# A change to a kernel

A Trainium2 kernel in Tile for eight cores. Each change is traced through the code before it is run; then its result is given, and at the end why.

## The inputs

From the reference program:

~~~python
kernel_name = 'mk_adaln_d1_jaxref_r4_e1a56e'
~~~

The reference program's inputs, by name, type and shape, before any split over the cores:

~~~text
L0_attn_x: bfloat16 [4, 2048, 256]
L0_attn_w_qkv: bfloat16 [256, 768]
L0_attn_w_proj: bfloat16 [256, 256]
L0_attn_b_proj: bfloat16 [256]
L0_ffn_gate_w: bfloat16 [8, 256]
L0_ffn_w_gate: bfloat16 [8, 256, 352]
L0_ffn_w_up: bfloat16 [8, 256, 352]
L0_ffn_w_down: bfloat16 [8, 352, 256]
L0_ffn_sw_gate: bfloat16 [256, 704]
L0_ffn_sw_up: bfloat16 [256, 704]
L0_ffn_sw_down: bfloat16 [704, 256]
L0_c: bfloat16 [4, 256]
L0_wmod: bfloat16 [256, 1536]
~~~

## The kernel

This version passes the check below.

~~~python
import numpy as np
import concourse.bass as bass
import concourse.tile as tile
from concourse import mybir
BF = mybir.dt.bfloat16
F32 = mybir.dt.float32
I32 = mybir.dt.int32
A = mybir.ActivationFunctionType
OP = mybir.AluOpType
AX = mybir.AxisListType
S, D, H, HD = 2048, 256, 16, 16
E, F, FS = 8, 352, 704
NF = 28
EF = E * F
EPS = 1e-5
SAFE = 60.0
def input_shard_spec():
    b = ("core_a", "core_b")
    return {"L0_attn_x": (b, None, None), "L0_c": (b, None)}
def _tables():
    import ml_dtypes
    bf = ml_dtypes.bfloat16
    inv = 1.0 / 10000.0 ** (np.arange(0, HD, 2, dtype=np.float32) / HD)
    p = np.arange(128)
    ropek = np.zeros((2, 128, 16, 3, 8), np.float32)
    ropeq = np.zeros((2, 128, 8, 3, 8), np.float32)
    mask = np.zeros((2, 128, 64), np.float32)
    nmask = np.zeros((2, 128, 2, 4, 128), np.float32)
    for c in range(2):
        for b in range(16):
            own = p < 64
            pos = 128 * b + 2 * (p % 64) + np.where(own, c, 1 - c)
            a = pos[:, None].astype(np.float32) * inv[None]
            ropek[c, :, b, 0], ropek[c, :, b, 1], ropek[c, :, b, 2] = np.cos(a), np.sin(a), -np.sin(a)
        for i in range(8):
            a = (256 * i + 2 * p + c)[:, None].astype(np.float32) * inv[None]
            ropeq[c, :, i, 0], ropeq[c, :, i, 1], ropeq[c, :, i, 2] = np.cos(a), np.sin(a), -np.sin(a)
        kpos = 2 * (p % 64) + np.where(p < 64, c, 1 - c)
        qpos = 2 * np.arange(64) + c
        mask[c] = np.where(kpos[:, None] <= qpos[None, :], 3e38, 0.0)
        for t in range(2):
            for b in range(4):
                qp = 256 * t + 2 * p + c
                nmask[c, :, t, b] = np.where(128 * b + kpos[None, :] <= qp[:, None], 0.0, -1e30)
    ropeq *= 0.25
    ident = np.eye(128, dtype=np.float32)
    tri = np.zeros((128, 8, 8), np.float32)
    for e in range(8):
        tri[:, e, :e] = 1.0
    return dict(
        ropek=ropek.reshape(2, 128, -1).astype(bf),
        ropeq=ropeq.reshape(2, 128, -1).astype(bf),
        mask=mask.astype(bf),
        nmask=nmask.reshape(2, 128, -1).astype(bf),
        identb=ident.astype(bf),
        identf=ident,
        tri=tri.reshape(128, 64),
    )
def kernel(tc, ins, outs):
    nc = tc.nc
    out = outs[0]
    T = {k: nc.inline_tensor(v, name=f"tbl_{k}") for k, v in _tables().items()}
    x, cvec, wmod_d = ins["L0_attn_x"], ins["L0_c"], ins["L0_wmod"]
    par = nc.sync.partition_id() % 2
    cdram = nc.dram_tensor("cdram", [5, 8, 256], BF)
    from contextlib import ExitStack
    with ExitStack() as st:
        con = st.enter_context(tc.sbuf_pool(name="con", bufs=1))
        wk = st.enter_context(tc.sbuf_pool(name="wk", bufs=2))
        ppool = st.enter_context(tc.sbuf_pool(name="pp", bufs=4))
        ps = st.enter_context(tc.psum_pool(name="ps", bufs=1))
        ET = mybir.EngineType
        GROUPS = [(0, 1), (2, 3), (4, 5), (6,), (7,)]
        pending = []
        def drain(keep=0):
            while len(pending) > keep:
                pending.pop(0)()
        def work(shape, dt=F32, name="work"):
            drain(2)
            return ps.tile(shape, dt, name=name, tag="work", bufs=3)
        identb = con.tile([128, 128], BF, name="identb")
        identf = con.tile([128, 128], F32, name="identf")
        xo = con.tile([128, 8, D], BF, name="xo")
        xt = con.tile([128, 8, D], BF, name="xt")
        xv = x[:, :, :].rearrange("o (i p two) d -> two p (o i) d", p=128, two=2)
        other = 1 - par
        def load_x(G):
            nc.sync.dma_start(out=xo[:, 2 * G:2 * G + 2, :], in_=xv[bass.ds(par, 1), :, 2 * G:2 * G + 2, :].squeeze(0))
            nc.sync.dma_start(out=xt[:, 2 * G:2 * G + 2, :], in_=xv[bass.ds(other, 1), :, 2 * G:2 * G + 2, :].squeeze(0))
        cT = con.tile([128, 2], BF, name="cT")
        wmod = con.tile([128, 2, 6 * D], BF, name="wmod", tag="wm")
        wmv = wmod_d[:, :].rearrange("(k p) n -> p k n", p=128)
        wqkv = con.tile([128, 2, 768], BF, name="wqkv")
        ropek = con.tile([128, 16, 3, 8], BF, name="ropek")
        ropeq = con.tile([128, 8, 3, 8], BF, name="ropeq")
        mask = con.tile([128, 64], BF, name="mask")
        nmask = con.tile([128, 2, 512], BF, name="nmask")
        kmax = con.tile([128, 1], F32, name="kmax")
        wproj = con.tile([128, 2, D], BF, name="wproj")
        bproj = con.tile([128, D], BF, name="bproj")
        gatew = con.tile([8, D], BF, name="gatew")
        tri = con.tile([128, 8, 8], F32, name="tri")
        wg = con.tile([128, 2, NF * 128], BF, name="wg")
        wu = con.tile([128, 2, NF * 128], BF, name="wu")
        wd = con.tile([128, NF, D], BF, name="wd")
        mhalf = con.tile([128, 4], F32, name="mhalf")
        th = con.tile([128, 2], F32, name="th")
        sc = con.tile([128, 2], BF, name="sc")
        modv = con.tile([128, 8], F32, name="modv")
        def load_early():
            load_x(0)
            with nc.allow_non_contiguous_dma(reason="256 elements"):
                nc.scalar.dma_start(out=cT[:], in_=cvec[0, :].rearrange("(k p) -> p k", p=128))
            nc.scalar.dma_start(out=wmod[:, :, 0:512], in_=wmv[:, :, 0:512])
            nc.scalar.dma_start(out=identb[:], in_=T["identb"][:, :])
            nc.scalar.dma_start(out=identf[:], in_=T["identf"][:, :])
            nc.sync.dma_start(out=wqkv[:], in_=ins["L0_attn_w_qkv"][:, :].rearrange("(k p) n -> p k n", p=128))
            nc.sync.dma_start(out=ropek[:].rearrange("p a b c -> p (a b c)"), in_=T["ropek"][bass.ds(par, 1), :, :].squeeze(0))
            nc.sync.dma_start(out=ropeq[:].rearrange("p a b c -> p (a b c)"), in_=T["ropeq"][bass.ds(par, 1), :, :].squeeze(0))
            nc.sync.dma_start(out=mask[:], in_=T["mask"][bass.ds(par, 1), :, :].squeeze(0))
            load_x(1)
            nc.sync.dma_start(out=wmod[:, :, 512:], in_=wmv[:, :, 512:])
            for G in range(2, 4):
                load_x(G)
            nc.sync.dma_start(out=nmask[:].rearrange("p a b -> p (a b)"), in_=T["nmask"][bass.ds(par, 1), :, :].squeeze(0))
            nc.sync.dma_start(out=wproj[:], in_=ins["L0_attn_w_proj"][:, :].rearrange("(k p) n -> p k n", p=128))
            nc.sync.dma_start(out=bproj[:], in_=ins["L0_attn_b_proj"][:].unsqueeze(0).to_broadcast([128, D]))
            nc.sync.dma_start(out=gatew[:], in_=ins["L0_ffn_gate_w"][:, :])
            nc.sync.dma_start(out=tri[:].rearrange("p a b -> p (a b)"), in_=T["tri"][:, :])
            for w, en, sn in ((wg, "L0_ffn_w_gate", "L0_ffn_sw_gate"), (wu, "L0_ffn_w_up", "L0_ffn_sw_up")):
                nc.sync.dma_start(out=w[:, :, EF:EF + FS], in_=ins[sn][:, :].rearrange("(k p) f -> p k f", p=128))
                for k in range(2):
                    nc.sync.dma_start(
                        out=w[:, k, 0:EF].rearrange("p (e f) -> p e f", e=E),
                        in_=ins[en][:, k * 128:(k + 1) * 128, :].rearrange("e p f -> p e f"),
                    )
            nc.sync.dma_start(
                out=wd[:, 0:22, :], in_=ins["L0_ffn_w_down"][:, :, :].rearrange("e f d -> (e f) d").rearrange("(t p) d -> p t d", p=128)
            )
            nc.sync.dma_start(out=wd[:, 22:27, :], in_=ins["L0_ffn_sw_down"][0:640, :].rearrange("(t p) d -> p t d", p=128))
            nc.sync.dma_start(out=wd[0:64, 27, :], in_=ins["L0_ffn_sw_down"][640:704, :])
        def mod_cols(dst, blocks):
            pm = work([128, 512], name="pm")
            for n, blk in enumerate(blocks):
                for k in range(2):
                    nc.tensor.matmul(pm[:, n:n + 1], lhsT=wmod[:, k, blk * 128:(blk + 1) * 128], rhs=sc[:, k:k + 1],
                                     start=(n == 0 and k == 0), stop=(k == 1), skip_group_check=True)
            nc.vector.tensor_copy(modv[:, dst:dst + 2], pm[:, 0:2])
            nc.vector.tensor_scalar_add(modv[:, dst + 2:dst + 4], pm[:, 2:4], 1.0)
        def mod_first():
            nc.scalar.activation(th[:], cT[:], A.Tanh, scale=0.5)
            nc.vector.tensor_scalar(out=th[:], in0=th[:], scalar1=0.5, scalar2=0.5, op0=OP.mult, op1=OP.add)
            nc.vector.tensor_tensor(out=sc[:], in0=th[:], in1=cT[:], op=OP.mult)
            mod_cols(0, (0, 1, 2, 3))
        qpad = [con.tile([128, 2, H, 32], BF, name=f"qpad{G}") for G in range(2)]
        kpad = [con.tile([128, 4, H, 32], BF, name=f"kpad{G}") for G in range(2)]
        KT = con.tile([128, 4, S], BF, name="KT")
        QT = con.tile([128, 4, 1024], BF, name="QT")
        V = [con.tile([128, 4, H, 32], BF, name=f"V{G}") for G in range(4)]
        def vpad(G):
            nc.gpsimd.memset(V[G][:, :, :, 16:32], 0.0)
            nc.gpsimd.memset(V[G][:, :, :, 16:17], 1.0)
        preps, posts, bulk = [], [], []
        def pads(G):
            nc.gpsimd.memset(kpad[G][:, :, :, 16:32], 0.0)
            nc.gpsimd.memset(kpad[G][:, :, :, 16:17], 1.0)
            nc.gpsimd.memset(qpad[G][:, :, :, 16:32], 0.0)
        gab = con.tile([128, 2, D], F32, name="gab")
        bg = con.tile([128, D], F32, name="bg")
        gT = con.tile([128, 2, 8], F32, name="gT")
        def setup2():
            mod_cols(4, (6, 7, 8, 9))
            yield 250
            pg = work([128, 2, D], name="pg")
            for k in range(2):
                for n, blk in enumerate((2, 5)):
                    nc.tensor.matmul(pg[:, n, :], lhsT=sc[:, k:k + 1].to_broadcast([128, 128]), rhs=wmod[:, k, blk * D:(blk + 1) * D],
                                     start=(n == 0 and k == 0), stop=(k == 1), skip_group_check=True)
            sgn = wk.tile([128, 2, D], F32, name="sgn", tag="f2k", bufs=3)
            mag = wk.tile([128, 2, D], F32, name="mag", tag="f2k", bufs=3)
            nc.vector.tensor_scalar(out=sgn[:], in0=pg[:], scalar1=0.0, scalar2=2.0, op0=OP.is_ge, op1=OP.mult)
            nc.vector.tensor_scalar_mul(mag[:], pg[:], -1.0)
            nc.vector.tensor_tensor(out=mag[:], in0=mag[:], in1=pg[:], op=OP.max)
            yield 500
            nc.vector.tensor_scalar_max(mag[:], mag[:], 0.25)
            nc.vector.scalar_tensor_tensor(out=gab[:], in0=sgn[:], scalar=-1.0, in1=mag[:], op0=OP.add, op1=OP.mult)
            nc.vector.tensor_scalar_mul(gab[:, 1, :], gab[:, 1, :], 0.5)
            yield 260
            for k in range(2):
                nc.gpsimd.tensor_tensor(out=wproj[:, k, :], in0=wproj[:, k, :], in1=gab[:, 0, :], op=OP.mult)
            yield 260
            nc.gpsimd.tensor_tensor(out=bg[:], in0=bproj[:], in1=gab[:, 0, :], op=OP.mult)
            yield 260
            for G in (2, 3):
                vpad(G)
                yield 260
            pgt = work([128, 2, 8], BF, name="pgt")
            for k in range(2):
                nc.tensor.transpose(pgt[:, k, :], gatew[:, k * 128:(k + 1) * 128], identb[0:8, 0:8])
            nc.vector.tensor_copy(gT[:], pgt[:])
            yield 100
        def ln_stats(tiles, tag):
            n = len(tiles)
            mv = wk.tile([128, n, 2], F32, name=f"mv_{tag}")
            for j, t in enumerate(tiles):
                s6 = wk.tile([128, 6], F32, name=f"s6_{tag}", bufs=4)
                nc.vector.bn_stats(s6[:], t)
                nc.vector.bn_aggr(mv[:, j, :], s6[:])
            rs = wk.tile([128, n], F32, name=f"rs_{tag}")
            nc.vector.tensor_scalar_add(rs[:], mv[:, :, 1], EPS)
            nc.gpsimd.tensor_tensor(out=rs[:], in0=rs[:], in1=mhalf[:, 0:n], op=OP.pow)
            return mv, rs
        def prep(G):
            act = G < 2
            srcs = [xo[:, 2 * G, :], xo[:, 2 * G + 1, :], xt[:, 2 * G, :], xt[:, 2 * G + 1, :]]
            if G == 0:
                mod_first()
            mv, rs = ln_stats(srcs, "a")
            xn = wk.tile([128, 4, D], BF, name="xn", tag="xn")
            yield 0
            for j in range(4):
                nc.vector.tensor_scalar(out=xn[:, j, :], in0=srcs[j], scalar1=mv[:, j, 0:1], scalar2=rs[:, j:j + 1], op0=OP.subtract, op1=OP.mult)
            yield 0
            hT = wk.tile([128, 2, 4, 128], BF, name="hT", bufs=1)
            for k in range(2):
                pt = work([128, 4, 128], BF, name="pt")
                for j in range(4):
                    nc.tensor.transpose(pt[:, j, :], xn[:, j, k * 128:(k + 1) * 128], identb[:])
                for par_ in range(2):
                    o_ = hT[:, k, :, par_ * 64:(par_ + 1) * 64]
                    i_ = pt[:, 2 * par_:2 * par_ + 2, :].rearrange("p i (a r) -> p (i a) r", a=2)
                    if par_ and act:
                        nc.scalar.activation(o_, i_, A.Identity, scale=modv[:, 2 + k:3 + k], bias=modv[:, k:k + 1])
                    else:
                        nc.vector.tensor_scalar(out=o_, in0=i_, scalar1=modv[:, 2 + k:3 + k], scalar2=modv[:, k:k + 1], op0=OP.mult, op1=OP.add)
                yield 300
            hTo = wk.tile([128, 2, 256], BF, name="hTo", bufs=1)
            nc.vector.tensor_copy(hTo[:].rearrange("p k (b r) -> p k b r", r=64), hT[:, :, :, 0:64])
            sqk = wk.tile([128, 4, H, 16], BF, name="sqk", tag="xn")
            sqq = wk.tile([128, 2, H, 16], BF, name="sqq", bufs=1)
            def rope(dst, ps_, tab, sq):
                if act:
                    raw = wk.tile([128, 256], BF, name="raw", bufs=3)
                    nc.scalar.copy(raw[:], ps_)
                    nc.scalar.activation(sq, ps_.rearrange("p (h d) -> p h d", h=H), A.Square)
                    ps_ = raw[:]
                src = ps_.rearrange("p (h t d) -> p h t d", h=H, t=2)
                t1 = wk.tile([128, H, 2, 8], BF, name="t1")
                t2 = wk.tile([128, H, 2, 8], BF, name="t2")
                nc.vector.tensor_tensor(out=t1[:].rearrange("p h t d -> p (h t) d"), in0=src.rearrange("p h t d -> p (h t) d"),
                                        in1=tab[:, 0:1, :].to_broadcast([128, 2 * H, 8]), op=OP.mult)
                nc.vector.tensor_tensor(out=t2[:, :, 0, :], in0=src[:, :, 1, :], in1=tab[:, 2:3, :].to_broadcast([128, H, 8]), op=OP.mult)
                nc.vector.tensor_tensor(out=t2[:, :, 1, :], in0=src[:, :, 0, :], in1=tab[:, 1:2, :].to_broadcast([128, H, 8]), op=OP.mult)
                nc.gpsimd.tensor_tensor(out=dst, in0=t1[:].rearrange("p h t d -> p h (t d)"), in1=t2[:].rearrange("p h t d -> p h (t d)"), op=OP.add)
            for b in range(4):
                pk = work([128, 512], name="pk")
                for k in range(2):
                    nc.tensor.matmul(pk[:], lhsT=hT[:, k, b, :], rhs=wqkv[:, k, 256:768], start=(k == 0), stop=(k == 1))
                rope(kpad[G % 2][:, b, :, 0:16], pk[:, 0:256], ropek[:, 4 * G + b, :, :], sqk[:, b])
                if act:
                    nc.scalar.copy(V[G][:, b, :, 0:16], pk[:, 256:512].rearrange("p (h d) -> p h d", h=H))
                else:
                    nc.vector.tensor_copy(V[G][:, b, :, 0:16], pk[:, 256:512].rearrange("p (h d) -> p h d", h=H))
                yield 430
            for t in range(2):
                pq = work([128, 256], name="pq")
                for k in range(2):
                    nc.tensor.matmul(pq[:], lhsT=hTo[:, k, t * 128:(t + 1) * 128], rhs=wqkv[:, k, 0:256], start=(k == 0), stop=(k == 1))
                rope(qpad[G % 2][:, t, :, 0:16], pq[:], ropeq[:, 2 * G + t, :, :], sqq[:, t])
                yield 220
            if not act:
                kp, qp = kpad[G % 2], qpad[G % 2]
                nc.gpsimd.tensor_tensor(out=sqk[:], in0=kp[:, :, :, 0:16], in1=kp[:, :, :, 0:16], op=OP.mult)
                nc.gpsimd.tensor_tensor(out=sqq[:], in0=qp[:, :, :, 0:16], in1=qp[:, :, :, 0:16], op=OP.mult)
            for b2 in range(2):
                pt = work([128, 4, 256], BF, name="ptk")
                for g in range(4):
                    for b in range(2):
                        nc.tensor.transpose(pt[:, g, b * 128:(b + 1) * 128], kpad[G % 2][:, 2 * b2 + b, 4 * g:4 * g + 4, :].rearrange("p h d -> p (h d)"), identb[:])
                d_ = KT[:, :, G * 512 + b2 * 256:G * 512 + (b2 + 1) * 256]
                if act and b2:
                    nc.scalar.copy(d_, pt[:])
                else:
                    nc.vector.tensor_copy(d_, pt[:])
                yield 430
            nrm = wk.tile([128, 6, H], F32, name="nrm", bufs=1)
            mxs = wk.tile([128, 1], F32, name="mxs")
            nc.vector.tensor_reduce(out=nrm[:, 0:4, :], in_=sqk[:], axis=AX.X, op=OP.add)
            pt = work([128, 4, 256], BF, name="ptq")
            for g in range(4):
                for t in range(2):
                    nc.tensor.transpose(pt[:, g, t * 128:(t + 1) * 128], qpad[G % 2][:, t, 4 * g:4 * g + 4, :].rearrange("p h d -> p (h d)"), identb[:])
            nc.vector.tensor_copy(QT[:, :, G * 256:(G + 1) * 256], pt[:])
            nc.vector.tensor_reduce(out=nrm[:, 4:6, :], in_=sqq[:], axis=AX.X, op=OP.add)
            if not act:
                nc.vector.tensor_scalar_mul(nrm[:, 4:6, :], nrm[:, 4:6, :], 16.0)
            nc.vector.tensor_reduce(out=mxs[:], in_=nrm[:].rearrange("p b h -> p (b h)"), axis=AX.X, op=OP.max)
            if G:
                nc.vector.tensor_tensor(out=mxs[:], in0=mxs[:], in1=kmax[:], op=OP.max)
            nc.vector.tensor_copy(kmax[:], mxs[:])
            yield 430
            pm = work([1, 128], name="pmx")
            nc.tensor.transpose(pm[:], mxs[:], identf[:])
            m2 = wk.tile([1, 1], F32, name="m2")
            nc.vector.tensor_reduce(out=m2[:], in_=pm[:], axis=AX.X, op=OP.max)
            fl = wk.tile([1, 1], I32, name="fl")
            nc.vector.tensor_scalar(out=fl[:], in0=m2[:], scalar1=4 * SAFE, scalar2=None, op0=OP.is_gt)
            yield 60
            flag = nc.values_load(fl[0:1, 0:1], engines=(ET.PE, ET.DVE), min_val=0, max_val=1)
            drain()
            with tc.If(flag > 0):
                shift(G)
        def shift(G):
            qp = qpad[G % 2]
            m = wk.tile([128, 2, H, 4], F32, name="rmax", bufs=1)
            for t in range(2):
                for g in range(4):
                    for c in range(G + 1):
                        s_ = [ps.tile([128, 512], F32, name="s", tag="s", bufs=4) for _ in range(4)]
                        for j in range(4):
                            nc.tensor.matmul(s_[j][:], lhsT=QT[32 * j:32 * j + 32, g, (2 * G + t) * 128:(2 * G + t + 1) * 128],
                                             rhs=KT[32 * j:32 * j + 32, g, c * 512:(c + 1) * 512], start=True, stop=True)
                            if c == G:
                                nc.vector.tensor_tensor(out=s_[j][:], in0=s_[j][:], in1=nmask[:, t, :], op=OP.add)
                            nc.vector.tensor_reduce(out=m[:, t, 4 * g + j, c:c + 1], in_=s_[j][:], axis=AX.X, op=OP.max)
            mr = wk.tile([128, 2 * H], F32, name="mr", bufs=1)
            nc.vector.tensor_reduce(out=mr[:], in_=m[:, :, :, 0:G + 1].rearrange("p t h c -> p (t h) c"), axis=AX.X, op=OP.max)
            for t in range(2):
                nc.vector.tensor_scalar_mul(qp[:, t, :, 16], mr[:, t * H:(t + 1) * H], -1.0)
            pt = work([128, 4, 256], BF, name="ptq")
            for g in range(4):
                for t in range(2):
                    nc.tensor.transpose(pt[:, g, t * 128:(t + 1) * 128], qp[:, t, 4 * g:4 * g + 4, :].rearrange("p h d -> p (h d)"), identb[:])
            nc.vector.tensor_copy(QT[:, :, G * 256:(G + 1) * 256], pt[:])
            nc.vector.memset(qp[:, :, :, 16:17], 0.0)
        def units(grp):
            tiles = GROUPS[grp]
            G = tiles[0] // 2
            nt = len(tiles)
            Q0 = tiles[0] * 128
            O = wk.tile([128, 2, D], BF, name="O")
            res = []
            def pair(gp):
                env = {}
                def score(s, g, c0, blk, q0, n):
                    for j in range(4):
                        nc.tensor.matmul(s[j][:, c0:c0 + n], lhsT=KT[32 * j:32 * j + 32, g, blk * 128:(blk + 1) * 128],
                                         rhs=QT[32 * j:32 * j + 32, g, q0:q0 + n], start=True, stop=True, skip_group_check=True)
                def banks():
                    return [ps.tile([128, 512], F32, name="s", tag="s", bufs=4) for _ in range(4)]
                def av_blocks(P, parts):
                    if "av" not in env:
                        env["av"] = ps.tile([128, 2, 256], F32, name="av", tag="av", bufs=1)
                        env["seen"] = set()
                    for g, c0, blk, q, n in parts:
                        for j in range(4):
                            nc.tensor.matmul(env["av"][32 * j:32 * j + 32, g % 2, q:q + n], lhsT=V[blk // 4][:, blk % 4, 4 * g + j, :],
                                             rhs=P[:, j, c0:c0 + n], start=j not in env["seen"], stop=False, skip_group_check=True)
                            env["seen"].add(j)
                def full(parts):
                    d = {}
                    n = nt * 128
                    def qk():
                        d["s"] = banks()
                        for i, (g, blk) in enumerate(parts):
                            score(d["s"], g, i * n, blk, Q0, n)
                        d["P"] = ppool.tile([128, 4, 512], BF, name="P")
                    def ex(j):
                        nc.scalar.activation(d["P"][:, j, :], d["s"][j][:], A.Exp)
                    def av():
                        av_blocks(d["P"], [(g, i * n, blk, 0, n) for i, (g, blk) in enumerate(parts)])
                    return qk, ex, None, av
                def mul_mask(v):
                    m = mask[:].unsqueeze(1).unsqueeze(1).to_broadcast([128, v.shape[1], v.shape[2], 64])
                    nc.vector.tensor_tensor(out=v, in0=v, in1=m, op=OP.min)
                def diag1(g):
                    d = {}
                    def qk():
                        d["s"] = s = banks()
                        score(s, g, 0, 4 * G + 1, Q0 + 64, 192)
                        score(s, g, 192, 4 * G, Q0, 256)
                        d["P"] = ppool.tile([128, 4, 512], BF, name="P")
                    def ex(j):
                        nc.scalar.activation(d["P"][:, j, 0:448], d["s"][j][:, 0:448], A.Exp)
                    def fix():
                        mul_mask(d["P"][:, :, 0:384].rearrange("p j (b c) -> p j b c", b=2)[:, :, :, 0:64])
                    def av():
                        av_blocks(d["P"], [(g, 0, 4 * G + 1, 64, 192), (g, 192, 4 * G, 0, 256)])
                    return qk, ex, fix, av
                def diag2(ti, q):
                    d = {}
                    A_ = 2 * ti
                    def qk():
                        d["s"] = s = banks()
                        for g in (0, 1):
                            score(s, 2 * gp + g, 192 * g, A_ + 1, ti * 128 + 64, 64)
                            score(s, 2 * gp + g, 192 * g + 64, A_, ti * 128, 128)
                        d["P"] = ppool.tile([128, 4, 512], BF, name="P")
                    def ex(j):
                        nc.scalar.activation(d["P"][:, j, 0:384], d["s"][j][:, 0:384], A.Exp)
                    def fix():
                        for g in (0, 1):
                            mul_mask(d["P"][:, :, 192 * g:192 * g + 128].rearrange("p j (b c) -> p j b c", b=2))
                    def av():
                        av_blocks(d["P"], [z for g in (0, 1) for z in ((2 * gp + g, 192 * g, A_ + 1, q + 64, 64), (2 * gp + g, 192 * g + 64, A_, q, 128))])
                        N = nt * 128
                        oT = wk.tile([128, 2, 256], BF, name="oT")
                        nc.vector.tensor_copy(oT[:, :, 0:N], env["av"][:, :, 0:N])
                        def norm():
                            pn = work([128, 2, 2, 4, 32], BF, name="pn")
                            for t in range(nt):
                                for g in (0, 1):
                                    nc.tensor.transpose(pn[:, t, g, :, :].rearrange("p h d -> p (h d)"), oT[:, g, t * 128:(t + 1) * 128], identb[:])
                            rec = wk.tile([128, 2, 8, 1], F32, name="rec")
                            pv = pn[:].rearrange("p t g h d -> p t (g h) d")
                            nc.vector.reciprocal(rec[:, 0:nt], pv[:, 0:nt, :, 16:17])
                            nc.vector.tensor_tensor(out=O[:, 0:nt, 128 * gp:128 * gp + 128].rearrange("p t (h d) -> p t h d", h=8),
                                                    in0=pv[:, 0:nt, :, 0:16], in1=rec[:, 0:nt].to_broadcast([128, nt, 8, 16]), op=OP.mult)
                            yield 250
                        posts.append(norm())
                    return qk, ex, fix, av
                g0, g1 = 2 * gp, 2 * gp + 1
                if nt == 2:
                    for g in (g0, g1):
                        for u in range(2 * G):
                            res.append(full([(g, 2 * u), (g, 2 * u + 1)]))
                    res.append(diag1(g0))
                    res.append(diag1(g1))
                    res.append(diag2(tiles[1], 128))
                else:
                    nb = 2 * tiles[0]
                    for g in (g0, g1):
                        for u in range(nb // 4):
                            res.append(full([(g, 4 * u + i) for i in range(4)]))
                    if nb % 4:
                        res.append(full([(g, nb - 2 + i) for g in (g0, g1) for i in range(2)]))
                    res.append(diag2(tiles[0], 0))
            pair(0)
            pair(1)
            return O, res
        sink = {}
        def post(grp, O):
            tiles = GROUPS[grp]
            nt = len(tiles)
            N = nt * 128
            last = grp == len(GROUPS) - 1
            OT = wk.tile([128, 2, 256], BF, name="OT")
            pt = work([128, 2, 256], BF, name="po")
            for k in range(2):
                for t in range(nt):
                    nc.tensor.transpose(pt[:, k, t * 128:(t + 1) * 128], O[:, t, k * 128:(k + 1) * 128], identb[:])
            nc.vector.tensor_copy(OT[:, :, 0:N], pt[:, :, 0:N])
            xb = wk.tile([128, 2, D], F32, name="xb", bufs=1)
            for t in range(nt):
                nc.gpsimd.tensor_tensor(out=xb[:, t, :], in0=xo[:, tiles[t], :], in1=bg[:], op=OP.add)
            yield 250
            pp_ = work([128, 2, 256], name="pp")
            for t in range(nt):
                for k in range(2):
                    nc.tensor.matmul(pp_[:, t, :], lhsT=OT[:, k, t * 128:(t + 1) * 128], rhs=wproj[:, k, :], start=(t == 0 and k == 0), stop=(k == 1), skip_group_check=True)
            x1 = wk.tile([128, 2, D], F32, name="x1")
            nc.vector.tensor_tensor(out=x1[:, 0:nt], in0=pp_[:, 0:nt], in1=xb[:, 0:nt], op=OP.add)
            mv, rs = ln_stats([x1[:, t, :] for t in range(nt)], f"b{nt}")
            yield 430
            xn = wk.tile([128, 2, D], F32, name="xn2", tag="f2k", bufs=3)
            for t in range(nt):
                nc.vector.tensor_scalar(out=xn[:, t, :], in0=x1[:, t, :], scalar1=mv[:, t, 0:1], scalar2=rs[:, t:t + 1], op0=OP.subtract, op1=OP.mult)
            yield 0
            pt = work([128, 2, 256], name="px")
            for k in range(2):
                for t in range(nt):
                    nc.tensor.transpose(pt[:, k, t * 128:(t + 1) * 128], xn[:, t, k * 128:(k + 1) * 128], identf[:])
            h32 = wk.tile([128, 2, 256], F32, name="h32", tag="f2k", bufs=3)
            hb = wk.tile([128, 2, 256], BF, name="hb")
            for k in range(2):
                nc.vector.tensor_scalar(out=h32[:, k, 0:N], in0=pt[:, k, 0:N], scalar1=modv[:, 6 + k:7 + k], scalar2=modv[:, 4 + k:5 + k], op0=OP.mult, op1=OP.add)
            if last:
                nc.vector.tensor_copy(hb[:, :, 0:N], h32[:, :, 0:N])
            else:
                nc.gpsimd.tensor_copy(hb[:, :, 0:N], h32[:, :, 0:N])
            sink[grp] = d = dict(x1=x1, hb=hb)
            yield 430
            pl = work([128, 2, 8], name="pl")
            for t in range(nt):
                for k in range(2):
                    nc.tensor.matmul(pl[:, t, :], lhsT=h32[:, k, t * 128:(t + 1) * 128], rhs=gT[:, k, :], start=(t == 0 and k == 0), stop=(k == 1), skip_group_check=True)
            mx = wk.tile([128, 2], F32, name="mx")[:, 0:nt]
            nc.vector.tensor_reduce(out=mx, in_=pl[:, 0:nt], axis=AX.X, op=OP.max)
            lg = wk.tile([128, 2, 8], F32, name="lg")[:, 0:nt]
            nc.vector.tensor_tensor(out=lg, in0=pl[:, 0:nt], in1=mx.unsqueeze(2).to_broadcast([128, nt, 8]), op=OP.subtract)
            yield 100
            nc.scalar.activation(lg, lg, A.Exp)
            sm = wk.tile([128, 2], F32, name="sm")[:, 0:nt]
            nc.vector.tensor_reduce(out=sm, in_=lg, axis=AX.X, op=OP.add)
            nc.vector.reciprocal(sm, sm)
            pr = wk.tile([128, 2, 8], F32, name="pr")[:, 0:nt]
            nc.vector.tensor_tensor(out=pr, in0=lg, in1=sm.unsqueeze(2).to_broadcast([128, nt, 8]), op=OP.mult)
            cnt = wk.tile([128, 2, 8], F32, name="cnt")[:, 0:nt]
            gt = wk.tile([128, 2, 8, 8], F32, name="gt", bufs=1)[:, 0:nt]
            eq = wk.tile([128, 2, 8, 8], F32, name="eq", bufs=1)[:, 0:nt]
            oth = pr.unsqueeze(2).to_broadcast([128, nt, 8, 8])
            me = pr.unsqueeze(3).to_broadcast([128, nt, 8, 8])
            nc.vector.tensor_tensor(out=gt, in0=oth, in1=me, op=OP.is_gt)
            nc.vector.tensor_tensor(out=eq, in0=oth, in1=me, op=OP.is_equal)
            nc.vector.tensor_tensor(out=eq, in0=eq, in1=tri[:].unsqueeze(1).to_broadcast([128, nt, 8, 8]), op=OP.mult)
            nc.vector.tensor_tensor(out=gt, in0=gt, in1=eq, op=OP.add)
            nc.vector.tensor_reduce(out=cnt, in_=gt, axis=AX.X, op=OP.add)
            yield 0
            cw = wk.tile([128, 2, 8], F32, name="cw")
            nc.vector.scalar_tensor_tensor(out=cw[:, 0:nt], in0=cnt, scalar=1.5, in1=pr, op0=OP.is_lt, op1=OP.mult)
            nc.vector.tensor_reduce(out=sm, in_=cw[:, 0:nt], axis=AX.X, op=OP.add)
            nc.vector.tensor_scalar(out=sm, in0=sm, scalar1=1e-20, scalar2=0.4, op0=OP.add, op1=OP.mult)
            nc.vector.reciprocal(sm, sm)
            nc.vector.tensor_tensor(out=cw[:, 0:nt], in0=cw[:, 0:nt], in1=sm.unsqueeze(2).to_broadcast([128, nt, 8]), op=OP.mult)
            yield 0
            pc = work([8, 256], name="pc")
            for t in range(nt):
                nc.tensor.transpose(pc[:, t * 128:(t + 1) * 128], cw[:, t, :], identf[:])
            cb = wk.tile([8, 256], BF, name="cb")
            nc.vector.tensor_copy(cb[:, 0:N], pc[:, 0:N])
            yield 150
            Cb = wk.tile([128, E, 256], BF, name="Cb", bufs=1)
            if last:
                for e4 in range(2):
                    pb = work([128, 4, 128], name="pb")
                    for i in range(4):
                        e = 4 * e4 + i
                        nc.tensor.matmul(pb[:, i, :], lhsT=identb[0:8, e:e + 1].to_broadcast([8, 128]), rhs=cb[:, 0:N], start=(i == 0), stop=True, skip_group_check=True)
                    nc.scalar.copy(Cb[:, 4 * e4:4 * e4 + 4, 0:N], pb[:])
                    yield 220
            else:
                nc.sync.dma_start(out=cdram[grp, :, 0:N], in_=cb[:, 0:N])
                nc.sync.dma_start(out=Cb[:, :, 0:N], in_=cdram[grp, :, 0:N].unsqueeze(0).to_broadcast([128, E, N]))
            d["Cb"] = Cb
            if not last:
                bulk.append(ffn(grp))
        hF = con.tile([128, NF, 256], BF, name="hF")
        hs = con.tile([128, E, 2, 256], BF, name="hs")
        FORD = list(range(22, 28)) + list(range(22))
        def batches(nt):
            if nt == 2:
                return [(f,) for f in FORD]
            return [(22, 23), (24, 25), (26,), (27,)] + [(f, f + 1) for f in range(0, 22, 2)]
        def segs(f):
            r = f * 128
            while r < (f + 1) * 128:
                e = r // F
                r2 = min((e + 1) * F, (f + 1) * 128)
                if r - f * 128 == 32:
                    r2 = min(r2, r + 32)
                yield e, r - f * 128, r2 - f * 128
                r = r2
        def gu_mm(gu, fs, N, hb):
            first = True
            for i, f in enumerate(fs):
                n = 64 if f == 27 else 128
                c = slice(i * N, (i + 1) * N)
                for k in range(2):
                    nc.tensor.matmul(gu[0:n, 0, c], lhsT=wg[:, k, f * 128:f * 128 + n], rhs=hb[:, k, 0:N], start=first, stop=(k == 1), skip_group_check=True)
                    first = False
                for e, a0, a1 in (segs(f) if f < 22 else [(None, 0, n)]):
                    for k in range(2):
                        nc.tensor.matmul(gu[a0:a1, 1, c], lhsT=wu[:, k, f * 128 + a0:f * 128 + a1], rhs=hb[:, k, 0:N] if e is None else hs[:, e, k, 0:N],
                                         start=False, stop=(k == 1), skip_group_check=True)
        def gu_act(gu, fs, N, copy_u=False):
            n = 64 if fs[0] == 27 else 128
            W = N * len(fs)
            tt = wk.tile([128, 256], BF, name="tt", bufs=3)
            nc.scalar.activation(tt[0:n, 0:W], gu[0:n, 0, 0:W], A.Tanh, scale=0.5)
            u = gu[0:n, 1, 0:W]
            if copy_u:
                uc = wk.tile([128, 256], BF, name="uc", tag="raw", bufs=3)
                nc.scalar.copy(uc[0:n, 0:W], u)
                u = uc[0:n, 0:W]
            aa = wk.tile([128, 256], BF, name="aa", bufs=3)
            nc.vector.scalar_tensor_tensor(out=aa[0:n, 0:W], in0=tt[0:n, 0:W], scalar=1.0, in1=gu[0:n, 0, 0:W], op0=OP.add, op1=OP.mult)
            m = len(fs)
            nc.vector.tensor_tensor(out=hF[0:n, fs[0]:fs[0] + m, 0:N], in0=aa[0:n, 0:W].rearrange("p (m n) -> p m n", m=m),
                                    in1=u.rearrange("p (m n) -> p m n", m=m), op=OP.mult)
        def down(y, f, t, first, stop):
            n = 64 if f == 27 else 128
            nc.tensor.matmul(y, lhsT=hF[0:n, f, t * 128:(t + 1) * 128], rhs=wd[0:n, f, :], start=first, stop=stop, skip_group_check=True)
        def scale_h(e, N, hb, Cb, eng):
            eng.tensor_tensor(out=hs[:, e, :, 0:N], in0=hb[:, :, 0:N], in1=Cb[:, e:e + 1, 0:N].to_broadcast([128, 2, N]), op=OP.mult)
        def finish_o(o, y, x1, t, eng):
            yg = wk.tile([128, D], F32, name="yg")
            nc.vector.tensor_tensor(out=yg[:], in0=y[:], in1=gab[:, 1, :], op=OP.mult)
            eng.tensor_tensor(out=o[:, t, :], in0=yg[:], in1=x1[:, t, :], op=OP.add)
        later = []
        def ffn(grp):
            nt = len(GROUPS[grp])
            N = nt * 128
            d = sink[grp]
            x1, hb, Cb = d["x1"], d["hb"], d["Cb"]
            e = 0
            for i, fs in enumerate(batches(nt)):
                while e < 8 and (i * (3 - nt)) >= 2 + int(2.75 * e):
                    scale_h(e, N, hb, Cb, nc.gpsimd)
                    e += 1
                gu = work([128, 2, 256], name="gu")
                gu_mm(gu, fs, N, hb)
                pending.append(lambda gu=gu, fs=fs: gu_act(gu, fs, N))
                yield 430
            yield None
            drain()
            o = wk.tile([128, 2, D], BF, name="o")
            for t in range(nt):
                y = work([128, 256], name="y")
                for i, f in enumerate(FORD):
                    down(y[:], f, t, i == 0, i == NF - 1)
                    if i % 4 == 3:
                        yield 430
                finish_o(o, y, x1, t, nc.gpsimd)
            later.append([3, lambda: send(grp, o)])
        every = con.tile([128, 8, 2, D], BF, name="every", tag="wm")
        ov = out[:, :, :].rearrange("b (i p two) d -> p b two i d", p=128, two=2)
        def send(grp, o):
            tiles = GROUPS[grp]
            nt = len(tiles)
            last = grp == len(GROUPS) - 1
            ev = every[:, :, 0:nt, :].rearrange("p r t d -> p r (t d)") if nt == 2 else wk.tile([128, E, 256], BF, name="Cb", bufs=1)[:] if last else every[:, :, 0, :]
            with tc.collective(replica_groups=[list(range(8))], shared_outs=[ev], sems=1) as cc:
                (recv,) = cc.sems
                cc.remote_dma_broadcast_einops(ev, o[:, 0:nt, :].rearrange("p t d -> p (t d)"), remote_sem=recv, repeat="R p f -> S p R f")
                cc.wait_inc(recv, 16, acquire=[ev])
            for r in range(8):
                (nc.scalar if last and r % 2 else nc.sync).dma_start(
                    out=ov[:, r // 2, r % 2, tiles[0]:tiles[0] + nt, :], in_=ev[:, r, :].rearrange("p (t d) -> p t d", t=nt))
        def ffn_last(grp, rest):
            N = 128
            d = sink[grp]
            x1, hb = d["x1"], d["hb"]
            o = wk.tile([128, 2, D], BF, name="o")
            y = None
            lag = []
            for i, fs in enumerate(batches(1)):
                if i < 4:
                    next(rest, None)
                    next(rest, None)
                if i == 4:
                    for _ in rest:
                        pass
                    for e in range(8):
                        scale_h(e, N, hb, d["Cb"], nc.vector if e < 3 or e % 2 else nc.gpsimd)
                gu = ps.tile([128, 2, 256], F32, name="gul", tag="s", bufs=4)
                gu_mm(gu, fs, N, hb)
                gu_act(gu, fs, N, True)
                lag.append(fs)
                if i == 6:
                    y = work([128, 256], name="y")
                while y is not None and len(lag) > 3:
                    for f0 in lag.pop(0):
                        down(y[:], f0, 0, f0 == FORD[0], False)
            for fs in lag:
                for f0 in fs:
                    down(y[:], f0, 0, False, f0 == FORD[-1])
            finish_o(o, y, x1, 0, nc.vector)
            send(grp, o)
        def run(gen):
            for _ in gen:
                pass
        credit = [0.0]
        SLOT = 1400
        def pull(q):
            while q:
                try:
                    return next(q[0])
                except StopIteration:
                    q.pop(0)
            return None
        def slot(n_prep=1):
            for it in list(later):
                it[0] -= 1
                if it[0] <= 0:
                    later.remove(it)
                    it[1]()
            credit[0] = min(credit[0] + SLOT, SLOT)
            for q in (preps,) * n_prep + (posts,):
                c = pull(q)
                if c is not None:
                    credit[0] -= c
            n = 0
            while credit[0] > 0 and n < 3 and len(pending) < 2:
                c = pull(bulk)
                if c is None:
                    break
                credit[0] -= c
                n += 1
        with tc.manual_schedule(engines={ET.PE, ET.Activation, ET.DVE, ET.Pool}):
            load_early()
            nc.gpsimd.memset(mhalf[:], -0.5)
            pads(0)
            vpad(0)
            run(prep(0))
            pads(1)
            preps.append(prep(1))
            pull(preps)
            pull(preps)
            vpad(1)
            waiting = []
            bulk.append(setup2())
            for grp in range(len(GROUPS)):
                O, us = units(grp)
                def start_post(grp=grp, O=O):
                    posts.append(post(grp, O))
                for i, (qk, ex, fix, av) in enumerate(us):
                    qk()
                    drain()
                    for j in range(4):
                        ex(j)
                    if fix:
                        fix()
                    if len(waiting) > 1:
                        waiting.pop(0)()
                    slot(3 if grp == 0 else 2 - i % 2 if grp == 1 else 1)
                    done = av
                    if i == len(us) - 1:
                        def done(av=av, sp=start_post):
                            av()
                            sp()
                    waiting.append(done)
                while preps:
                    drain()
                    slot()
                if grp < 2:
                    preps.append(prep(grp + 2))
            while waiting:
                waiting.pop(0)()
            while len(posts) > 1:
                drain()
                slot()
            while len(bulk) > 1:
                drain()
                pull(bulk)
                pull(bulk)
            rest = posts.pop(0)
            for _ in range(4):
                drain()
                next(rest)
                for _ in range(2):
                    pull(bulk)
            while bulk:
                drain()
                pull(bulk)
                pull(bulk)
            drain()
            for it in later:
                it[1]()
            ffn_last(len(GROUPS) - 1, rest)
~~~

## The check

Each version is built for the chip and then run in the instruction-level simulator with its race detector on. The run must end, and the outputs must be finite and agree with the reference within bounds. A version can fail by a data race, a semaphore race, a deadlock, NaN or inf, wrong values, a read of memory that it has not written, or a refusal by the build. The simulator fills memory that was never written with NaN and refuses most reads of bytes that still belong to an earlier tile. Tile gives a tile its slot at its first write; tiles of one tag take their slots in the order in which the code first writes them, while other ready work may be reordered; a deadlock over slots is found when the kernel is built.

## Change 1, to the kernel above

~~~diff
--- before.py
+++ after.py
@@ -176,8 +176,8 @@
                 for n, blk in enumerate((2, 5)):
                     nc.tensor.matmul(pg[:, n, :], lhsT=sc[:, k:k + 1].to_broadcast([128, 128]), rhs=wmod[:, k, blk * D:(blk + 1) * D],
                                      start=(n == 0 and k == 0), stop=(k == 1), skip_group_check=True)
-            sgn = wk.tile([128, 2, D], F32, name="sgn", tag="f2k", bufs=3)
-            mag = wk.tile([128, 2, D], F32, name="mag", tag="f2k", bufs=3)
+            sgn = wk.tile([128, 2, D], F32, name="sgn", tag="f2k", bufs=2)
+            mag = wk.tile([128, 2, D], F32, name="mag", tag="f2k", bufs=2)
             nc.vector.tensor_scalar(out=sgn[:], in0=pg[:], scalar1=0.0, scalar2=2.0, op0=OP.is_ge, op1=OP.mult)
             nc.vector.tensor_scalar_mul(mag[:], pg[:], -1.0)
             nc.vector.tensor_tensor(out=mag[:], in0=mag[:], in1=pg[:], op=OP.max)
@@ -458,11 +458,11 @@
             for t in range(nt):
                 for k in range(2):
                     nc.tensor.matmul(pp_[:, t, :], lhsT=OT[:, k, t * 128:(t + 1) * 128], rhs=wproj[:, k, :], start=(t == 0 and k == 0), stop=(k == 1), skip_group_check=True)
-            x1 = wk.tile([128, 2, D], F32, name="x1")
+            x1 = wk.tile([128, nt, D], F32, name=f"x1_{nt}")
             nc.vector.tensor_tensor(out=x1[:, 0:nt], in0=pp_[:, 0:nt], in1=xb[:, 0:nt], op=OP.add)
             mv, rs = ln_stats([x1[:, t, :] for t in range(nt)], f"b{nt}")
             yield 430
-            xn = wk.tile([128, 2, D], F32, name="xn2", tag="f2k", bufs=3)
+            xn = wk.tile([128, 2, D], F32, name="xn2", tag="f2k", bufs=2)
             for t in range(nt):
                 nc.vector.tensor_scalar(out=xn[:, t, :], in0=x1[:, t, :], scalar1=mv[:, t, 0:1], scalar2=rs[:, t:t + 1], op0=OP.subtract, op1=OP.mult)
             yield 0
@@ -470,7 +470,7 @@
             for k in range(2):
                 for t in range(nt):
                     nc.tensor.transpose(pt[:, k, t * 128:(t + 1) * 128], xn[:, t, k * 128:(k + 1) * 128], identf[:])
-            h32 = wk.tile([128, 2, 256], F32, name="h32", tag="f2k", bufs=3)
+            h32 = wk.tile([128, 2, 256], F32, name="h32", tag="f2k", bufs=2)
             hb = wk.tile([128, 2, 256], BF, name="hb")
             for k in range(2):
                 nc.vector.tensor_scalar(out=h32[:, k, 0:N], in0=pt[:, k, 0:N], scalar1=modv[:, 6 + k:7 + k], scalar2=modv[:, 4 + k:5 + k], op0=OP.mult, op1=OP.add)
@@ -587,7 +587,11 @@
             nc.vector.tensor_tensor(out=yg[:], in0=y[:], in1=gab[:, 1, :], op=OP.mult)
             eng.tensor_tensor(out=o[:, t, :], in0=yg[:], in1=x1[:, t, :], op=OP.add)
         later = []
+        tail = []
         def ffn(grp):
+            if tail:
+                yield from ffn_tail(grp)
+                return
             nt = len(GROUPS[grp])
             N = nt * 128
             d = sink[grp]
@@ -626,7 +630,7 @@
             for r in range(8):
                 (nc.scalar if last and r % 2 else nc.sync).dma_start(
                     out=ov[:, r // 2, r % 2, tiles[0]:tiles[0] + nt, :], in_=ev[:, r, :].rearrange("p (t d) -> p t d", t=nt))
-        def ffn_last(grp, rest):
+        def ffn_tail(grp):
             N = 128
             d = sink[grp]
             x1, hb = d["x1"], d["hb"]
@@ -634,23 +638,24 @@
             y = None
             lag = []
             for i, fs in enumerate(batches(1)):
-                if i < 4:
-                    next(rest, None)
-                    next(rest, None)
                 if i == 4:
-                    for _ in rest:
-                        pass
-                    for e in range(8):
-                        scale_h(e, N, hb, d["Cb"], nc.vector if e < 3 or e % 2 else nc.gpsimd)
+                    while "Cb" not in d:
+                        yield 0
+                if i >= 4:
+                    while d.setdefault("e", 0) < min(8, i // 2 + 2 if i > 4 else 3):
+                        e = d["e"]
+                        scale_h(e, N, hb, d["Cb"], nc.vector if e < 3 else nc.gpsimd)
+                        d["e"] += 1
                 gu = ps.tile([128, 2, 256], F32, name="gul", tag="s", bufs=4)
                 gu_mm(gu, fs, N, hb)
                 gu_act(gu, fs, N, True)
                 lag.append(fs)
-                if i == 6:
+                if i == 5:
                     y = work([128, 256], name="y")
                 while y is not None and len(lag) > 3:
                     for f0 in lag.pop(0):
                         down(y[:], f0, 0, f0 == FORD[0], False)
+                yield 430
             for fs in lag:
                 for f0 in fs:
                     down(y[:], f0, 0, False, f0 == FORD[-1])
@@ -731,19 +736,20 @@
                 slot()
             while len(bulk) > 1:
                 drain()
-                pull(bulk)
-                pull(bulk)
-            rest = posts.pop(0)
-            for _ in range(4):
-                drain()
-                next(rest)
-                for _ in range(2):
-                    pull(bulk)
-            while bulk:
-                drain()
+                pull(posts)
                 pull(bulk)
                 pull(bulk)
             drain()
+            tail.append(1)
+            rest = posts.pop(0)
+            last = ffn_tail(len(GROUPS) - 1)
+            while bulk:
+                next(rest, None)
+                pull(bulk)
+                pull(bulk)
             for it in later:
                 it[1]()
-            ffn_last(len(GROUPS) - 1, rest)
+            while len(GROUPS) - 1 not in sink:
+                next(rest)
+            for _ in last:
+                next(rest, None)
~~~

### Trace

1. Hunks in order.
- `sgn`, `mag`, `xn2`, `h32`: tag `f2k` in `wk` goes from `bufs=3` to `bufs=2`.
- `x1`: tag `x1`, `[128, 2, D]`, becomes tag `x1_2` or `x1_1`, `[128, nt, D]`, still two slots each.
- `tail` list; `ffn(grp)` delegates to `ffn_tail` if `tail` is set at its first advance.
- `ffn_last` becomes generator `ffn_tail`: scale_h spread over batches, `y` (tag `work`) taken at i=5, yields added.
- End driver: `pull(posts)` inside `while len(bulk) > 1`, the four-step prelude gone, `rest` interleaved with bulk, several `drain()` calls gone.

2. Space. `f2k` slots are 2·256·4 = 2048 bytes per partition, so one fewer saves 2048. `x1` was 2·2048; now `x1_2` is 2·2048 and `x1_1` is 2·1024, which adds 2048. Net change is zero.

3. `f2k` with two slots. Could a third live tile be needed? `setup2` holds `sgn` and `mag` until `gab` is computed at its third advance. `post(0)` reads `bg`, written at the fifth, and the slot order of groups 0 and 1 is untouched, so both are free by then. Within a post, `xn2` dies at the transposes into `px`, and `h32` at the `pl` matmuls. Posts run one at a time (`next(q[0])`), so the next `xn2` finds its slot released by instructions already emitted.

4. `x1` use. Group 2 takes the `x1_2` slot of group 0, released by `finish_o` of `ffn(0)`; groups 3 and 4 take the two `x1_1` slots. Indices `x1[:, 0:nt]` and `x1[:, t, :]` with t < nt stay in bounds. This is looser than before.

5. How far is each generator at the end driver? `ffn` for nt=2 yields 28 gu steps, one None, 14 down steps. A slot takes two gu (`len(pending) < 2`) or up to three downs.
- `ffn(0)` is appended at slot 10 of group 1, gets 8 gu there, reaches 28 by slot 9 of group 2, and ends at slot 16.
- `ffn(1)` then has 12 gu at the end of group 2 and 28 at slot 7 of group 3. Its downs finish at slot 13, where `ffn(2)` gets its first gu.
- Group 4 has 16 slots. `ffn(2)` reaches gu 27 at slot 12, 28 and None at slot 13, then 3+3 downs: 6. `post(3)` ends at slot 10 and appends `ffn(3)`.

6. `while len(posts) > 1`: posts is [norm, post(4)]. The first slot gives norm and 3 downs (9); the second exhausts norm, takes post(4) step 1 and 3 downs (12). In `while len(bulk) > 1`, trip one does post step 2 and downs 13 and 14. Trip two does post step 3; its first pull ends `ffn(2)` and starts `ffn(3)`, its second is gu 2. Bulk has length 1, so the loop exits. `posts` still holds post(4), so `posts.pop(0)` is legal. `tail` is still empty when `ffn(3)` starts, so it takes the ordinary path.

7. `hb`, two slots: does hb(4) wait on hb(2) readers emitted later? hb(4) is written at post step 4, the first trip of `while bulk`. `ffn(2)` has already ended, so its readers precede it.

8. `Cb`, one slot: Cb(4) is first written at post step 9. Steps 4 to 8 go with trips 1 to 5, bringing `ffn(3)` to 2+10 = 12 gu steps. Its last scale_h, e=7, needs `i*2 >= 21`, i=11, which is the twelfth step. So it is emitted just before. Were the count one short, that scale_h would still sit on Pool, needing hb(3), Cb(3) and the old readers of `hs`, none behind the blocked ACT copy; no cycle would form there.

9. Removed `drain()` calls. In `while bulk`, `work` itself runs `drain(2)`, so two pending `gu` tiles plus one new tile fill the three `work` slots; each rest tile is read in its own step. `ffn` calls `drain()` before its downs, so every `gu_act` writing `hF` precedes its reader. `y` then holds one slot across yields with two left and pending empty.

10. `ffn(3)` has 23 yields, so about eleven trips remain; `rest` (ten yields) finishes within them and sets `d["Cb"]`. Sends of groups 2 and 3 come from `later` before `last` starts, so slots of `o` (two) are released before o(4). `sink[4]` exists, and `while "Cb" not in d` passes at once; otherwise the driver's `next(rest, None)` would advance it.

11. scale_h coverage in `ffn_tail`. Batch i≥4 uses f up to 2(i-4)+1, so the highest expert is floor((256(i-3)-1)/352). i=4 needs 0, has three; i=5 needs 1, has 4; i=8 needs 3, has 6; i=11 needs 5, has 7; i=14 needs 7, has 8. No `hs` block of group 3 is read in place of group 4's. The operands are SBUF on VectorE and GpSimd, so the bar on PSUM for GpSimd is not met here.

12. `y` at i=5: lag holds six batches, three are popped, beginning with f=22, so `start` is true first. The Trainium skill's PSUM page states that this flag clears the has_written bits of the bank; `y` owns its bank, so later downs accumulate. The remaining lag ends with f=21, `FORD[-1]`. Each `hF` block read was written by an earlier `gu_act`.

13. `gul` tiles use tag `s`, four slots, after all scores are emitted; each is read by its own `gu_act` at once. The final `send` takes `Cb` again after all eight scale_h reads.

14. Weighing: no fault survives. The riskiest access is the Cb(4) copy during `ffn(3)`; the line closing it is `while e < 8 and (i * (3 - nt)) >= 2 + int(2.75 * e)`, whose eighth scale_h is out by step 12. The remaining doubt is a miscount in the slot simulation. The forecast is a pass.

Verdict before the run: it passes the check (chance of passing: 82 in 100).

### Result

The version passed the check.

## Why change 1 passed

A near version deadlocked:

~~~text
concourse.bass_interp.DeadlockException: Deadlock detected!
Tile x1_5985 (needed by I-5986, InstTensorTensor from kernel.py::462) is waiting for a slot of tag 'x1' (without tag= or offset=, a tile's tag is its name) of pool 'wk' (bufs=2); all of that tag's slots are held by x1_4163, x1_5091.
Tile gu_6017 (needed by I-6018, InstMatmult from kernel.py::559) is waiting for a slot of tag 'work' of pool 'ps' (bufs=3); all of that tag's slots are held by gu_6007, pp_5982, y_5954.
If the tiles on a line above must be live at the same time, raise bufs= for their tag or give some of them another tag.
[cut]
~~~

From that version to this one:

~~~diff
--- before.py
+++ after.py
@@ -177,6 +177,6 @@
                     nc.tensor.matmul(pg[:, n, :], lhsT=sc[:, k:k + 1].to_broadcast([128, 128]), rhs=wmod[:, k, blk * D:(blk + 1) * D],
                                      start=(n == 0 and k == 0), stop=(k == 1), skip_group_check=True)
-            sgn = wk.tile([128, 2, D], F32, name="sgn", tag="f2k", bufs=3)
-            mag = wk.tile([128, 2, D], F32, name="mag", tag="f2k", bufs=3)
+            sgn = wk.tile([128, 2, D], F32, name="sgn", tag="f2k", bufs=2)
+            mag = wk.tile([128, 2, D], F32, name="mag", tag="f2k", bufs=2)
             nc.vector.tensor_scalar(out=sgn[:], in0=pg[:], scalar1=0.0, scalar2=2.0, op0=OP.is_ge, op1=OP.mult)
             nc.vector.tensor_scalar_mul(mag[:], pg[:], -1.0)
@@ -459,9 +459,9 @@
                 for k in range(2):
                     nc.tensor.matmul(pp_[:, t, :], lhsT=OT[:, k, t * 128:(t + 1) * 128], rhs=wproj[:, k, :], start=(t == 0 and k == 0), stop=(k == 1), skip_group_check=True)
-            x1 = wk.tile([128, 2, D], F32, name="x1")
+            x1 = wk.tile([128, nt, D], F32, name=f"x1_{nt}")
             nc.vector.tensor_tensor(out=x1[:, 0:nt], in0=pp_[:, 0:nt], in1=xb[:, 0:nt], op=OP.add)
             mv, rs = ln_stats([x1[:, t, :] for t in range(nt)], f"b{nt}")
             yield 430
-            xn = wk.tile([128, 2, D], F32, name="xn2", tag="f2k", bufs=3)
+            xn = wk.tile([128, 2, D], F32, name="xn2", tag="f2k", bufs=2)
             for t in range(nt):
                 nc.vector.tensor_scalar(out=xn[:, t, :], in0=x1[:, t, :], scalar1=mv[:, t, 0:1], scalar2=rs[:, t:t + 1], op0=OP.subtract, op1=OP.mult)
@@ -471,5 +471,5 @@
                 for t in range(nt):
                     nc.tensor.transpose(pt[:, k, t * 128:(t + 1) * 128], xn[:, t, k * 128:(k + 1) * 128], identf[:])
-            h32 = wk.tile([128, 2, 256], F32, name="h32", tag="f2k", bufs=3)
+            h32 = wk.tile([128, 2, 256], F32, name="h32", tag="f2k", bufs=2)
             hb = wk.tile([128, 2, 256], BF, name="hb")
             for k in range(2):
~~~

The fragile spot is `x1` of group 4. It is written in the second step of `post(4)`, reached by the added `pull(posts)` inside `while len(bulk) > 1`. At that point `ffn(2)` is still in its second `y`, and the last `finish_o` that reads `x1` of group 2 is emitted only in the next trip. `ffn(3)` has not started, so `x1` of group 3 is live too. Three `x1` tiles are needed at once.

Under one tag with two slots, the VectorE add writing `x1_5985` waits for a slot, and the VectorE multiply in `finish_o` stands behind it, because `tc.manual_schedule` keeps VectorE's instructions in the order written. The GpSimd add that reads `x1` of group 2 needs that multiply's `yg`, so the slot is never released. The near version's message shows this: slots held by `x1_4163` and `x1_5091` (groups 2 and 3, the last two written before it), with `y_5954` unreleased and `gu_6017` waiting behind it.

`name=f"x1_{nt}"` decides the pass: without `tag=` or `offset=`, a tile's tag is its name, as the message states. Group 2 (nt=2) uses `x1_2`; groups 3 and 4 use the two slots of `x1_1`. Cutting `f2k` to two slots saves 2048 bytes per partition, exactly what `x1_1` adds.

In the starting kernel, `post(4)` took that step only after `ffn(2)` had been pulled to its end.

On a chip. No chip run of this version is shown, and a pass in the simulator leaves that open.

The trace in hindsight. The forecast was right. No step states a falsehood. Step 4 decided it, by placing group 2 in `x1_2` and groups 3 and 4 in `x1_1`; step 2's zero net space also holds.

Step 6 counted post step 2 before `ffn(2)` ended, yet the trace never joined this to the three live `x1` tiles. Step 14 therefore named the `Cb` copy as riskiest and missed the real danger.

The near version's ids fit step 6: five down pulls after `y_5954` give 20 matmuls, post step 1 gives 7 tiles and instructions, and the next is `pp_5982`. That settles the slot-count doubt at this point.

To carry over. When a driver loop starts interleaving one generator's steps with another's tail, count the tiles of each tag live at the moved first write, and check whether the reader that frees a slot, or an instruction it depends on, is emitted later on the same engine, kept in order by `tc.manual_schedule`.
